# A change to a kernel

A Trainium2 kernel in raw Bass. Each change is traced through the code before it is run; then its result is given, and at the end why.

## The inputs

The reference program's inputs, by name, type and shape:

~~~text
L0_attn_x: float32 [1, 2048, 512]
L0_attn_ln1_g: float32 [512]
L0_attn_ln1_b: float32 [512]
L0_attn_ln2_g: float32 [512]
L0_attn_ln2_b: float32 [512]
L0_attn_tm_g: float32 [512]
L0_attn_tm_b: float32 [512]
L0_attn_time_decay: float32 [512]
L0_attn_time_first: float32 [512]
L0_attn_Wk: float32 [512, 512]
L0_attn_Wv: float32 [512, 512]
L0_attn_Wr: float32 [512, 512]
L0_attn_Wo: float32 [512, 512]
L0_attn_bo: float32 [512]
L0_attn_cm_g: float32 [512]
L0_attn_cm_b: float32 [512]
L0_attn_Wck: float32 [512, 2048]
L0_attn_Wcv: float32 [2048, 512]
L0_attn_Wcr: float32 [512, 512]
L0_ffn_gate_w: float32 [512, 32]
L0_ffn_e_bias: float32 [32]
L0_ffn_Wu: float32 [32, 512, 256]
L0_ffn_Wd: float32 [32, 256, 512]
L0_ffn_Wsu: float32 [512, 1024]
L0_ffn_Wsd: float32 [1024, 512]
~~~

## The kernel

This version passes the check below. Parts that the changes do not touch are left out, as marked.

~~~python
import concourse.bass as bass
from concourse import mybir
from contextlib import ExitStack
F = mybir.dt.float32
R = mybir.dt.float32r
HALF = mybir.dt.float16
I32 = mybir.dt.int32
U32 = mybir.dt.uint32
ALU = mybir.AluOpType
ACT = mybir.ActivationFunctionType
AX = mybir.AxisListType.X
P = 128
T, H = 2048, 512
NT = T // P
# ... lines 15 to 17 left out
C = H // P
# ... lines 19 to 22 left out
E, EI, TOPK, GROUPS = 32, 256, 4, 4
ROUTE_SCALE = 2.5
EPS_OUT, EPS_IN = 1e-5, 1e-12
SLOT_TILES = T * TOPK // P + E
GROUP = 12
GROUP_MUL, GROUP_SHIFT = (1 << 17) // GROUP + 1, 17
PACK = 6
OWNER_BITS = 5
assert E == 1 << OWNER_BITS and SLOT_TILES % GROUP == 0 and GROUP % 4 == 0
assert all(n * GROUP_MUL >> GROUP_SHIFT == n // GROUP and n * GROUP_MUL < 1 << 24 for n in range(SLOT_TILES))
KB = 1024
SBUF0 = 16512
class Steps:
    def __init__(self, engine, sem, base=0):
        self.engine, self.sem, self.base, self.k = engine, sem, base, 0
    def do(self, instruction):
        self.k += 1
        instruction.then_inc(self.sem, 1)
        return self.k
    def sync(self, apart=False):
        (wait_apart if apart else type(self.engine).wait_ge)(self.engine, self.sem, self.base + self.k)
def wait_apart(engine, sem, value):
    engine.wait_ge(sem, value)
    engine.nop(nofuse=True)
def program(nc, a, out, scratch):
    ctx = ExitStack()
    sem_names = {}
    def sem(name):
        if name not in sem_names:
            sem_names[name] = ctx.enter_context(nc.semaphore(name))
        return sem_names[name]
    def at(name, shape, dt, kb):
        return nc.alloc_sbuf_tensor_at(name, shape, dt, offset=SBUF0 + int(kb * KB))
# ... lines 56 to 62 stand in the diff
        share_rows = h_d[:, H:H + E].rearrange("(n p) e -> p n e", p=P)
        shx_rows = shx_d[0:T].rearrange("(b j p) d -> b p j d", j=BT, p=P)
        spare_rows = [m[T:T + 2 * P].rearrange("(n p) (u d) -> p n u d", p=P, u=2) for m in (res_d, shx_d)]
        ident = at("ident", [P, P], F, 200.5)
        onesq = at("onesq", [P, P], F, 201)
        sbc = at("sbc", [P, H], F, 201.5)
        tf = at("tf", [P, C], F, 203.5)
        omtf = at("omtf", [P, C], F, 203.53125)
        ages = at("ages", [P, NT], F, 203.5625)
        mean0 = at("mean0", [P, NT], F, 203.625)
        rstd0 = at("rstd0", [P, NT], F, 203.6875)
        zrow = at("zrow", [P, H], HALF, 203.75)
        nsc = at("nsc", [P, 16, BT], F, 204.75)
        nsci = at("nsci", [P, 2, BT], I32, 205)
        bns = at("bns", [P, BT, 6], F, 205.0625)
        bna = at("bna", [P, BT, 2], F, 205.1875)
        tri = at("tri", [P, P], F, 205.25)
        wck = [at(f"wck_{s}", [P, C, CI], R, 32 * n) for n, s in enumerate(("hi", "lo"))]
        wcr = [at(f"wcr_{s}", [P, C, H], R, 64 + 8 * n) for n, s in enumerate(("hi", "lo"))]
        g1b = at("g1b", [P, 4, H], F, 80)
        tdb = at("tdb", [P, H], F, 88)
        bob = at("bob", [P, H], F, 205.75)
        xb = at("xb", [P, BT, H], F, 92)
        x1 = at("x1", [P, BT, H], F, 100)
        xln = at("xln", [P, BT, H], F, 108)
        dec = at("dec", [P, BT, H], F, 116)
        xlnT = at("xlnT", [P, C, BLK + 1], F, 124)
        mx = at("mx", [P, C, BLK], F, 132.25)
        mixT = [at(f"mixT_{s}", [P, C, BLK], R, 140.25 + 8 * n) for n, s in enumerate(("hi", "lo"))]
        zo = at("zo", [P, 2, H], F, 156.25)
        wr = [at(f"wr_{s}", [P, C, H], R, 160.25 + 8 * n) for n, s in enumerate(("hi", "lo"))]
        raw = at("raw", [P, C * H], F, 176.25)
        stage = at("stage", [P, C, 2, H], R, 184.25)
# ... lines 96 to 104 left out
        hb = at("hb", [P, BT, H], F, 128)
# ... lines 106 to 111 left out
        gwf = at("gwf", [P, C, E], F, 181.5)
        sgT = at("sgT", [E, BLK], F, 182)
        tmp = at("tmp", [P, BT, H], F, 186)
        scores = at("scores", [P, NT, E], F, 194)
        wsu = [at(f"wsu_{s}", [P, C, SI], R, 16 * n) for n, s in enumerate(("hi", "lo"))]
        wsd = [at(f"wsd_{s}", [P, NSI, H], R, 32 + 16 * n) for n, s in enumerate(("hi", "lo"))]
        hTb = at("hTb", [P, 2, 2, C, BLK], R, 64)
        so = at("so", [P, BT, H], F, 112)
        raw3 = [at("raw3a", [P, 2, C * 2 * P], F, 120), at("raw3b", [P, 2, C * 2 * P], F, 96)]
        big = [at(f"big{n}", [P, NT, E], F, kb) for n, kb in enumerate((186, 188, 190, 192, 196, 198))]
        cmp4 = at("cmp4", [P, E, E], F, 186)
        hot_p = at("hot_p", [P, 2, NT, P], HALF, 172.5)
        hot_q = at("hot_q", [P, 2, NT, SLOT_TILES], HALF, 152.5)
        iota_p = at("iota_p", [P, P], F, 180.5)
        iota_q = at("iota_q", [P, SLOT_TILES], F, 181)
        token = at("token", [P, NT], F, 181.375)
        four = at("four", [P, NT], F, 181.4375)
        before = at("before", [P, GROUPS, GROUPS], F, 181.5)
        top8 = at("top8", [P, NT, 8], F, 181.5625)
        ebias = at("ebias", [P, E], F, 182.0625)
        small = at("small", [P, 8, NT * GROUPS], F, 182.1875)
        smi = at("smi", [P, 2, NT * GROUPS], I32, 184.1875)
        slot_i = at("slot_i", [P, TOPK, NT], I32, 184.6875)
        share = at("share", [P, NT, E], F, 158.5)
        ends_i = at("ends_i", [P, E], I32, 185.1875)
        owner_i = at("owner_i", [P, SLOT_TILES], I32, 185.3125)
        passes_i = at("passes_i", [P, 2], I32, 185.6875)
        ids = at("ids", [P, SLOT_TILES], I32, 206.0)
        rows_i = at("rows_i", [P, SLOT_TILES], I32, 206.5)
        spare = at("spare", [P, SLOT_TILES], F, 207)
        hot_f = at("hot_f", [P, NT, SLOT_TILES], HALF, 96)
# ... lines 143 to 149 stand in the diff
        yo = at("yo", [P, YRING, H], F, 14)
        wds = at("wds", [P, 2, 2, EI // P * H], R, 34)
        idc = at("idc", [P, GROUP + 4], I32, 103.5)
        idy = at("idy", [P, GROUP], I32, 103.625)
        last = [at(f"last{n}", [P, 8, NT // 8 * H], F, kb) for n, kb in enumerate((104, 64))]
        bank = [ctx.enter_context(nc.psum_tensor(f"bank{i}", [P, 512], F)) for i in range(8)]
        block = ctx.enter_context(nc.Block())
        RSQRT_STEPS = 3 + 9
        def rsqrt(dve, st, v, y):
            half, t = nsci[:, 0], nsc[:, 15]
            st.do(nc.vector.tensor_scalar(half, v.bitcast(I32), 1, None, ALU.logical_shift_right))
            st.sync()
            st.do(nc.vector.tensor_scalar(nsci[:, 1], half, -1.0, float(0x5F3759DF), ALU.mult, ALU.add))
            st.sync()
            st.do(nc.vector.tensor_copy(y, nsci[:, 1].bitcast(F)))
            for _ in range(3):
                st.sync()
                st.do(nc.vector.scalar_tensor_tensor(out=t, in0=y, scalar=-0.5, in1=y, op0=ALU.mult, op1=ALU.mult))
                st.sync()
                st.do(nc.vector.tensor_tensor(t, t, v, ALU.mult))
                st.sync()
                st.do(nc.vector.scalar_tensor_tensor(out=y, in0=t, scalar=1.5, in1=y, op0=ALU.add, op1=ALU.mult))
            st.sync()
        STATS_STEPS = 2 * BT + 1
        NORM_A = STATS_STEPS + 2 * RSQRT_STEPS + 6
        NORM_B = STATS_STEPS + RSQRT_STEPS + 3 * BT - 1
        S1 = NORM_A + NORM_B
        def stats(dve, st, src, eps):
            for j in range(BT):
                st.do(nc.vector.bn_stats(bns[:, j], src[:, j]))
            st.sync(apart=True)
            for j in range(BT):
                st.do(nc.vector.bn_aggr(bna[:, j], bns[:, j]))
            st.sync()
            st.do(nc.vector.tensor_scalar(nsc[:, 1], bna[:, :, 1], eps, None, ALU.add))
            st.sync()
        def dve_norms_a(dve, b):
# ... lines 187 to 189 left out
            rsqrt(dve, st, nsc[:, 1], nsc[:, 2])
            mean_b, rstd_b = mean0[:, bass.ds(b * BT, BT)], rstd0[:, bass.ds(b * BT, BT)]
            st.do(nc.vector.tensor_scalar(mean_b, bna[:, :, 0], 1.0, None, ALU.mult))
            st.do(nc.vector.tensor_scalar(rstd_b, nsc[:, 2], 1.0, None, ALU.mult))
            st.do(nc.vector.tensor_tensor(nsc[:, 3], nsc[:, 2], nsc[:, 2], ALU.mult))
            st.sync()
            st.do(nc.vector.tensor_tensor(nsc[:, 3], nsc[:, 3], bna[:, :, 1], ALU.mult))
            st.sync()
            st.do(nc.vector.tensor_scalar(nsc[:, 3], nsc[:, 3], EPS_IN, None, ALU.add))
            st.sync()
            rsqrt(dve, st, nsc[:, 3], nsc[:, 4])
            st.do(nc.vector.tensor_tensor(nsc[:, 4], nsc[:, 4], nsc[:, 2], ALU.mult))
            st.sync()
            assert st.k == NORM_A, (st.k, NORM_A)
        def dve_norms_b(dve, b):
            st = Steps(dve, sem("s1_dve"), b * S1 + NORM_A)
            for j in range(BT):
                i = nc.vector.scalar_tensor_tensor(out=x1[:, j], in0=xb[:, j], scalar=bna[:, j, 0:1],
# ... lines 208 to 210 left out
            for j in range(BT):
                st.do(nc.vector.scalar_tensor_tensor(out=x1[:, j], in0=x1[:, j], scalar=nsc[:, 4, j:j + 1],
# ... lines 213 to 215 left out
            rsqrt(dve, st, nsc[:, 1], nsc[:, 2])
            for j in range(BT):
                st.do(nc.vector.scalar_tensor_tensor(out=x1[:, j], in0=x1[:, j], scalar=bna[:, j, 0:1],
# ... lines 219 to 221 left out
            for j in range(BT):
                nc.vector.scalar_tensor_tensor(out=xln[:, j], in0=x1[:, j], scalar=nsc[:, 2, j:j + 1],
# ... lines 224 to 313 left out
        def stage1_gpsimd(pool):
# ... lines 315 to 322 left out
            nc.gpsimd.iota(ages[:], [[-P, NT]], base=T - 1, channel_multiplier=-1,
# ... lines 324 to 373 left out
                for c in range(C):
                    i = nc.tensor.matmul(bank[4][:, h:h + 1], pv[:, c, h * P:(h + 1) * P], onesq[:, 0:1],
                                         start=c == 0, stop=c == C - 1)
            i.then_inc(sem("vm_in"), 1)
        def pe_row(pe):
            pe.wait_ge(sem("vmb_in"), C)
            pe.wait_ge(sem("wo_in"), 16)
            for h in range(C):
                i = nc.tensor.matmul(bank[5][:], vmb[:, h], wo[:, h], start=h == 0, stop=h == C - 1)
            i.then_inc(sem("srow_in"), 1)
        def stage1_tensor(pe):
            pe.sem_inc(sem("m_done"), 1)
            pe.wait_ge(sem("cst"), 5)
            for c in range(C):
                nc.tensor.matmul(bank[c][:], zrow[:, 0:P], zrow[:], start=True, stop=False)
            with pe.Fori(0, NB - 1) as b:
                pe_block1(pe, b)
            pe_block1(pe, NB - 1, last=True)
        def split_product(dst, lhs, rhs, n):
            parts = [(0, 0), (0, 1), (1, 0)]
            for c in range(n):
                for k, (l, r) in enumerate(parts):
                    i = nc.tensor.matmul(dst, lhs(l, c), rhs(r, c), start=c == 0 and k == 0,
                                         stop=c == n - 1 and k == 2)
            return i
        def vec(name):
            return a[name].partition_broadcast(P)
        x_rows = a["L0_attn_x"][0].rearrange("(b j p) d -> b p j d", j=BT, p=P)
        wck_rows = a["L0_attn_Wck"].rearrange("(c p) n -> c p n", p=P)
# ... lines 403 to 408 stand in the diff
                sp.dma_start(g1b[:, n], vec(f"L0_attn_{v}")).then_inc(sem("par_in"), 16)
            sp.dma_start(tdb[:], vec("L0_attn_time_decay")).then_inc(sem("par_in"), 16)
            sp.dma_start(bob[:], vec("L0_attn_bo")).then_inc(sem("par_in"), 16)
            sp.dma_start(tf[:], a["L0_attn_time_first"].rearrange("(c p) -> p c", p=P),
                         allow_slow_non_contiguous=True).then_inc(sem("par_in"), 16)
            sp.dma_start(raw[:].rearrange("p (c n) -> p c n", c=C), square("L0_attn_Wr")).then_inc(sem("raw_in"), 16)
            for name, credit in (("x_free", 1), ("xt_free", 1), ("xt_in", 2), ("z_free", 2), ("zo_st0", 16),
                                 ("zo_st1", 16), ("wst", 16)):
                sp.sem_inc(sem(name), credit)
            sp.wait_ge(sem("wlo"), 1)
            sp.dma_start(raw[:], wck_rows[0]).then_inc(sem("raw_in"), 16)
            sync_tokens(sp, 1)
            with sp.Fori(0, NB - 2) as b:
                sync_block1(sp, b, tokens=True)
            sync_block1(sp, NB - 2)
            sync_block1(sp, NB - 1, last=True)
        def sync_tokens(sp, b):
            wait_apart(sp, sem("x_free"), b + 1)
            sp.dma_start(xb[:], x_rows[bass.ds(b, 1)].rearrange("a p j d -> p (a j) d")).then_inc(sem("x_in"), 16)
        def sync_block1(sp, b, tokens=False, last=False):
            wait_apart(sp, sem("wlo"), 2 * b + 2)
            sp.dma_start(raw[:].rearrange("p (c n) -> p c n", c=C),
                         wcv_rows[bass.ds(b, 1)].rearrange("a p c n -> p (a c) n")).then_inc(sem("raw_in"), 16)
            if tokens:
                sync_tokens(sp, b + 2)
            if last:
                sync_squares(sp)
            wait_apart(sp, sem("wlo"), 2 * b + 3)
            if not last:
                sp.dma_start(raw[:], wck_rows[bass.ds(b + 1, 1)].rearrange("a p n -> p (a n)")).then_inc(sem("raw_in"), 16)
            if last:
                store_wcv(sp, b)
                sync_ahead(sp)
            for j in range(BT):
                wait_apart(sp, sem("z_free"), b * BT + j + 3)
                sp.dma_start(z_d[bass.ds((b * BT + j) * P, P)], zo[:, j % 2]).then_inc(sem(f"zo_st{j % 2}"), 16)
                if j == 1 and not last:
                    store_wcv(sp, b)
        def store_wcv(sp, b):
            sp.dma_start(wcv_d[bass.ds(b * C, C)].rearrange("c p m -> p c m"),
                         stage[:].bitcast(F).rearrange("p c s n -> p c (s n)")).then_inc(sem("wst"), 16)
        def sync_squares(sp):
            sp.wait_ge(sem("xln_in"), NB * BT)
            sp.dma_start(wv[:], square("L0_attn_Wv")).then_inc(sem("wv_in"), 16)
            sp.wait_ge(sem("dec_in"), NB * BT)
            sp.dma_start(wo[:], square("L0_attn_Wo")).then_inc(sem("wo_in"), 16)
        def sync_ahead(sp):
            sp.wait_ge(sem("m_fin"), 1)
            sp.dma_start(f1[:, 0], x_rows[0]).then_inc(sem("x2_in"), 16)
            sp.wait_ge(sem("xt_free"), NB + 1)
            sp.wait_ge(sem("zo_st0"), 32 + 16)
            sp.wait_ge(sem("zo_st1"), 32 + 16)
            sp.dma_start(f2[:], z_rows[0]).then_inc(sem("zl_in"), 16)
            sp.dma_start(raw[:].rearrange("p (c n) -> p c n", c=C), square("L0_attn_Wcr")).then_inc(sem("raw_in"), 16)
            for n, v in enumerate(("ln2_g", "ln2_b", "cm_g", "cm_b")):
                sp.dma_start(g2b[:, n], vec(f"L0_attn_{v}")).then_inc(sem("par2_in"), 16)
            sp.wait_ge(sem("x2_in"), 16)
# ... lines 466 to 471 stand in the diff
            st = Steps(dve, sem("front_dve"), b * FRONT)
            wait_apart(dve, sem("x2_in"), 16 * b + 16)
            if not isinstance(b, int):
                wait_apart(dve, sem("ht_st"), 16 * C * (b - 1) + 16)
                wait_apart(dve, sem("lg_in"), b - 1)
            for j in range(BT):
                st.do(nc.vector.tensor_scalar(tmp[:, j], xx(b, j), mean0[:, bass.ds(b * BT + j, 1)],
                                              rstd0[:, bass.ds(b * BT + j, 1)], ALU.subtract, ALU.mult))
            return st
        def dve_front(dve, b, st=None):
            if st is None:
                st = dve_front_x(dve, b)
            for j in range(BT):
                dve.wait_ge(sem("zs_in"), b * BT + j + 1)
                st.do(nc.vector.tensor_tensor(f2[:, j], f2[:, j], sbc[:], ALU.mult))
            st.sync()
            for j in range(BT):
                st.do(nc.vector.tensor_tensor(f2[:, j], f2[:, j], tmp[:, j], ALU.add))
            st.sync()
            for j in range(BT):
                st.do(nc.vector.tensor_tensor(xx(b, j), xx(b, j), f2[:, j], ALU.add))
            for n in (0, 2):
                stats(dve, st, f2, EPS_IN)
                rsqrt(dve, st, nsc[:, 1], nsc[:, 2])
                for j in range(BT):
                    st.do(nc.vector.scalar_tensor_tensor(out=f2[:, j], in0=f2[:, j], scalar=bna[:, j, 0:1],
                                                         in1=g2b[:, n], op0=ALU.subtract, op1=ALU.mult))
                st.sync()
                for j in range(BT):
                    i = nc.vector.scalar_tensor_tensor(out=f2[:, j], in0=f2[:, j], scalar=nsc[:, 2, j:j + 1],
                                                       in1=g2b[:, n + 1], op0=ALU.mult, op1=ALU.add)
                    st.do(i) if n == 0 else i.then_inc(sem("xc_in"), 1)
                if n == 0:
                    st.sync()
            dve.wait_ge(sem("xc_in"), b * BT + BT)
            assert st.k == FRONT, (st.k, FRONT)
        def dve_lo_xc(dve, b):
            for c in range(C):
                dve.wait_ge(sem("hiT_in"), b * C + c + 1)
                nc.vector.tensor_tensor(xcT[1][:, c, 1:BLK + 1], bank[6 + c % 2][:], xcT[0][:, c, 1:BLK + 1],
                                        ALU.subtract).then_inc(sem("loT_in"), 1)
        def dve_tail_a(dve, b):
            dve.wait_ge(sem("vc_done"), 2 + NCI * (b + 1))
            dve.wait_ge(sem("h_st"), 16 * b + 16)
            for j in range(BT):
                nc.vector.tensor_tensor(hb[:, j], rc[:, j], bank[j][:], ALU.mult).then_inc(sem("u_in"), 1)
        def dve_tail_b(dve, b):
            st = Steps(dve, sem("tail_dve"), b * TAIL)
            dve.wait_ge(sem("u_in"), 4 + b * BT + BT)
            for j in range(BT):
                nc.vector.tensor_tensor(xx(b, j), xx(b, j), hb[:, j], ALU.add).then_inc(sem("xp_in"), 1)
            wait_apart(dve, sem("xp_in"), b * BT + BT)
# ... lines 524 to 530 stand in the diff
        def dve_lo_h(dve, b):
            for c in range(C):
                dve.wait_ge(sem("hiTH_in"), b * C + c + 1)
                nc.vector.tensor_tensor(hT[c][:, 1], bank[6 + c % 2][:], hT[c][:, 0],
                                        ALU.subtract).then_inc(sem("loTH_in"), 1)
        def stage2_vector(dve, front):
            dve.wait_ge(sem("par2_in"), 16 * 4)
            dve_front(dve, 0, front)
            dve.wait_ge(sem("z_in"), NB * BT)
            for s in range(2):
                nc.vector.memset(xcT[s][:, :, 0:1].bitcast(F), 0.0).then_inc(sem("carry2"), 1)
            dve_lo_xc(dve, 0)
            dve.wait_ge(sem("gwhi"), 1)
            nc.vector.tensor_tensor(gw[1][:], gwf[:], gw[0][:], ALU.subtract).then_inc(sem("gwlo"), 1)
            dve_front(dve, 1)
            with dve.Fori(1, NB - 1) as b:
                dve_lo_xc(dve, b)
                dve_tail_a(dve, b - 1)
                dve_tail_b(dve, b - 1)
                dve_lo_h(dve, b - 1)
                dve_front(dve, b + 1)
            dve_lo_xc(dve, NB - 1)
            dve_tail_a(dve, NB - 2)
            dve_tail_b(dve, NB - 2)
            dve_lo_h(dve, NB - 2)
            lo3(dve, nc.vector, *ORDER3[:3])
            dve_tail_a(dve, NB - 1)
            lo3(dve, nc.vector, ORDER3[3])
            dve_tail_b(dve, NB - 1)
# ... lines 560 to 580 left out
        def act_inner(act, n, i, router=None):
            act.wait_ge(sem("kc_in"), n + 1)
            act.wait_ge(sem("klo_in"), n + 1)
            nc.scalar.activation(ra[:, i % 2], bank[4 + i % 2][:], ACT.Relu).then_inc(sem("kc_free"), 1)
# ... lines 585 to 619 left out
        def stage2_scalar(act):
            act.wait_ge(sem("gwf_in"), 16)
            nc.scalar.activation(gw[0][:], gwf[:], ACT.Copy).then_inc(sem("gwhi"), 1)
# ... lines 623 to 652 left out
        def pe_turn_norm(pe, b, c):
            if c >= 2:
                pe.wait_ge(sem("loTH_in"), 8 + b * C + c - 1)
            for j in range(BT):
                m = nc.tensor.transpose(bank[6 + c % 2][:, j * P:(j + 1) * P], hb[:, j, c * P:(c + 1) * P], ident[:])
# ... lines 658 to 726 left out
        def sp_tail2(sp, b):
# ... lines 728 to 731 left out
            sp.dma_start(h_rows[bass.ds(b, 1)].rearrange("a p j d -> p (a j) d"), hb[:]).then_inc(sem("h_st"), 16)
# ... lines 733 to 737 left out
        def sp_block2(sp, b, first=False, last=False):
            def ring(i):
                n = b * NCI + i
                if not (first and i < 4):
                    wait_apart(sp, sem("vc_done"), n - 1)
                sp.dma_start(vring[:, i % 4].bitcast(F), wcv_d[i]).then_inc(sem(f"vr_in{i % 4}"), 16)
            if not last:
                wait_apart(sp, sem("trT_in"), b * C + C)
                sp.dma_start(f2[:], z_rows[bass.ds(b + 1, 1)].rearrange("a p j d -> p (a j) d")).then_inc(sem("zl_in"), 16)
            for i in range(4):
                ring(i)
            if not first:
                sp_tail2(sp, b - 1)
                if not last:
                    wait_apart(sp, sem("xp_st"), 16 * b)
                    sp.dma_start(f1[:, bass.ds((b + 1) & 1, 1)].rearrange("p a j d -> p (a j) d"),
                                 x_rows[bass.ds(b + 1, 1)].rearrange("a p j d -> p (a j) d")).then_inc(sem("x2_in"), 16)
            ring(4)
            if not first:
                sp_hT(sp, b - 1)
            for i in range(5, NCI):
                ring(i)
        def stage2_sync(sp):
            for name, credit in (("u_in", 4), ("h_st", 16), ("kc_free", 2), ("klo_in", 2), ("vc_done", 2),
                                 ("loTH_in", 8), ("ht_st", 16),
                                 ("bs_st", 16), ("xt4", 2), ("u4", 2), ("r4", 2), ("at4", 2), ("al4", 2),
                                 ("d4", 2), ("y4", 2)):
                sp.sem_inc(sem(name), credit)
            sp.wait_ge(sem("cst"), 5)
            for n in range(2):
                for u in range(2):
# ... lines 769 to 775 stand in the diff
            sp.wait_ge(sem("wst"), 16 * NB + 16)
            sp_block2(sp, 0, first=True)
            with sp.Fori(1, NB - 1) as b:
                sp_block2(sp, b)
            sp_block2(sp, NB - 1, last=True)
        N3 = NB * NCI
        BETWEEN_AT = 2
        def pe_block3(pe, b, router=False, between=None):
            pe.wait_ge(sem("hb_in"), 16 * b + 16)
            def down(i):
                if i == 0:
                    if b == 0:
                        pe.wait_ge(sem("u_in"), NB * BT + 4)
                    else:
                        pe.wait_ge(sem("sh_in"), b * BT)
                pe.wait_ge(sem(f"wsd_lo{i // 4}"), i % 4 // 2 + 1)
                pe_inner_down(pe, N3 + b * NSI + i, i, NSI - 1, lambda s: wsd[s][:, i])
            rhs = lambda s, c: hTb[:, bass.ds(b & 1, 1), s, c].rearrange("p a t -> p (a t)")
            def up(i):
                pe.wait_ge(sem(f"wsu_lo{i // 4}"), i % 4 // 2 + 1)
                pe_inner_up(pe, N3 + b * NSI + i, i, wsu, rhs)
            for i in range(NSI):
                pe_inner(pe, NB - 1, i, N3 + b * NSI + i, up, down, router, NB * BT)
                if i == BETWEEN_AT and between:
                    between(pe)
            down(NSI - 2)
            down(NSI - 1)
        def pe_counts(pe):
            pe.wait_ge(sem("sel_in"), 1)
# ... lines 805 to 824 left out
        def act_hi3(act, *parts):
            for which, k in parts:
                act.wait_ge(sem(f"raw3_in{k % 2}"), 32 * (k // 2) + 32)
# ... lines 828 to 852 left out
                act_block3(act, b)
        def pool_numbers(pool):
            pool.wait_ge(sem("sc_in"), NB)
            nc.gpsimd.iota(iota_p[:], [[1, P]], base=0, channel_multiplier=0, allow_small_or_imprecise_dtypes=True)
            nc.gpsimd.iota(iota_q[:], [[1, SLOT_TILES]], base=0, channel_multiplier=0, allow_small_or_imprecise_dtypes=True)
            nc.gpsimd.iota(token[:], [[P, NT]], base=1, channel_multiplier=1, allow_small_or_imprecise_dtypes=True)
            nc.gpsimd.iota(four[:], [[TOPK, NT]], base=0, channel_multiplier=0, allow_small_or_imprecise_dtypes=True)
            nc.gpsimd.iota(spare[:], [[0, SLOT_TILES // 2], [P, 2]], base=T + 1, channel_multiplier=1,
                           allow_small_or_imprecise_dtypes=True)
            nc.gpsimd.memset(before[:], 1.0).then_inc(sem("num_in"), 1)
            pool.wait_ge(sem("num_in"), 1)
            nc.gpsimd.affine_select(out=before[:], in_=before[:], compare_op=ALU.is_gt, fill=0.0, base=0,
                                    pattern=[[1, GROUPS], [-1, GROUPS]], channel_multiplier=0).then_inc(sem("num_in"), 1)
        def pool_block3(pool, b, first=False, last=False):
            for i in range(NSI):
                pool_inner(pool, N3 + b * NSI + i, i)
                if first and i < 4:
                    lo3(pool, nc.gpsimd, ORDER3[4 + i])
                if first and i == TH_AT + 2:
                    pool_numbers(pool)
            if last:
                first_gathers(pool)
        def stage3_gpsimd(pool):
            pool_block3(pool, 0, first=True)
            with pool.Fori(1, NB - 1) as b:
                pool_block3(pool, b)
            pool_block3(pool, NB - 1, last=True)
        def sp_raw3(sp, k):
            if k >= 2:
# ... lines 882 to 894 stand in the diff
            sp.dma_start(wd4[:, s].rearrange("p (c n) -> p c n", n=H),
                         wd_rows[bass.ds(e, 1)].rearrange("a p c i -> p (a c) i")).then_inc(sem(f"w4_in{s}"), 16)
        def landed(sp, r, s):
            wait_apart(sp, sem(f"w4_in{s}"), 32 * r + 32)
            sp.sem_inc(sem("win"), 1)
        def first_experts(sp):
            sp.wait_ge(sem("wsu_lo1"), 2)
            sp.wait_ge(sem("wsd_lo1"), 2)
            sp.wait_ge(sem("lg_in"), NB)
            for s in range(4):
                load(sp, s, s)
        def stage3_sync(sp):
            sp.wait_ge(sem("trT_in"), NB * C)
            sp_raw3(sp, 0)
            sp_raw3(sp, 1)
            sp.wait_ge(sem("ht_st"), 16 * C + 16)
            sp.wait_ge(sem("rcp_in"), NB * BT)
            sp_hTb(sp, 0)
            sp_raw3(sp, 2)
            sp_raw3(sp, 3)
            sp.wait_ge(sem("hb_in"), 16)
            sp.wait_ge(sem("vc_done"), 2 + N3)
            sp_hTb(sp, 1)
            sp_tail2(sp, NB - 1)
            sp_hT(sp, NB - 1)
            sp.wait_ge(sem("sc_in"), NB)
            sp.dma_start(ebias[:], a["L0_ffn_e_bias"].partition_broadcast(P)).then_inc(sem("eb_in"), 16)
            for b in range(NB):
                if b + 2 < NB:
                    sp.wait_ge(sem("kc_in"), N3 + (b + 1) * NSI)
                    sp.wait_ge(sem("hb_in"), 16 * (b + 2))
                    if b + 2 == NB - 1:
                        sp.wait_ge(sem("ht_st"), 16 * C * NB + 16)
                    sp_hTb(sp, b + 2)
                if b == 1:
                    first_experts(sp)
                if b == 1:
                    sp.wait_ge(sem("share_in"), 1)
                    sp.wait_ge(sem("h_st"), 16 * NB + 16)
                    sp.dma_start(share_rows, share[:]).then_inc(sem("share_st"), 16)
                if b == 2:
                    for s in range(3):
                        landed(sp, 0, s)
                sp.wait_ge(sem("sh_in"), (b + 1) * BT)
                sp.dma_start(shx_rows[b], so[:]).then_inc(sem("bs_st"), 16)
        def routing_vector(dve):
            st = Steps(dve, sem("route"))
            v = nc.vector
            def run(instruction):
                st.do(instruction)
                st.sync()
            tt = lambda o, x, y, op: run(v.tensor_tensor(o, x, y, op))
            dve.wait_ge(sem("eb_in"), 16)
            dve.wait_ge(sem("num_in"), 2)
            sfc, wa, wb, sel, wc, wd = (m[:] for m in big)
            sc = scores[:]
            per_tile = lambda m: m.unsqueeze(2).to_broadcast([P, NT, E])
            tt(sfc, sc, ebias[:].unsqueeze(1).to_broadcast([P, NT, E]), ALU.add)
            g8 = sfc.rearrange("p n (g k) -> p (n g) k", k=8)
            hi, lo = (m.rearrange("p n e -> p (n e)")[:, 0:256].rearrange("p (g k) -> p g k", k=4) for m in (wa, wb))
            t, u = (m.rearrange("p n e -> p (n e)")[:, 256:384].rearrange("p (g k) -> p g k", k=2) for m in (wa, wb))
            tt(hi, g8[:, :, 0:4], g8[:, :, 4:8], ALU.max)
            tt(lo, g8[:, :, 0:4], g8[:, :, 4:8], ALU.min)
            for w in (2, 1):
                a0, a1, b0, b1 = hi[:, :, 0:w], hi[:, :, w:2 * w], lo[:, :, 0:w], lo[:, :, w:2 * w]
                tt(t[:, :, 0:w], a0, a1, ALU.min)
                tt(u[:, :, 0:w], b0, b1, ALU.max)
                tt(a0, a0, a1, ALU.max)
                tt(b0, t[:, :, 0:w], u[:, :, 0:w], ALU.max)
            gs = small[:, 0].rearrange("p (n g) -> p n g", g=GROUPS)
            tt(gs, hi[:, :, 0].rearrange("p (n g) -> p n g", g=GROUPS), lo[:, :, 0].rearrange("p (n g) -> p n g", g=GROUPS), ALU.add)
            shape4 = [P, NT, GROUPS, GROUPS]
# ... lines 967 to 1003 left out
            v.tensor_scalar(share[:], wa, ROUTE_SCALE, None, ALU.mult).then_inc(sem("share_in"), 1)
# ... lines 1005 to 1096 left out
        def x_count(i, t):
            return 16 * (GROUP // XRING) * i + 16 * (t // XRING) + 16
# ... lines 1099 to 1102 left out
        def stage4_tensor(pe):
            def tin(i, t, u):
                s = t % XRING
                pe.wait_ge(sem(f"xg_in{s}"), x_count(i, t))
                pe.wait_ge(sem("xt4"), GROUP * i + t + 1)
                for c in range(C):
                    m = nc.tensor.transpose(bank[u][:, c * P:(c + 1) * P], xg[s][:, c * P:(c + 1) * P], ident[:])
                m.then_inc(sem("t4"), 1)
            def up(g, u, e):
                pe.wait_ge(sem("win"), e + 1)
                pe.wait_ge(sem("xt4"), g + 3)
                pe.wait_ge(sem("r4"), g + 1)
                for c in range(C):
                    m = nc.tensor.matmul(bank[2 + u][:, 0:EI], xT4[:, u, c * P:(c + 1) * P],
                                         slot_of(wu4[:, :, c * EI:(c + 1) * EI], e), start=c == 0, stop=c == C - 1)
                m.then_inc(sem("u4"), 1)
            def turn(g, u):
                pe.wait_ge(sem("s4"), g + 1)
                pe.wait_ge(sem("al4"), g + 1)
                for c in range(EI // P):
                    m = nc.tensor.transpose(bank[4 + u][:, c * P:(c + 1) * P], a4[:, u, c * P:(c + 1) * P], ident[:])
                m.then_inc(sem("at4"), 1)
            def down(g, u):
# ... lines 1126 to 1128 left out
                split_product(bank[6 + u][:], lambda s, c: aT4[:, u, s, c * P:(c + 1) * P],
                              lambda s, c: wds[:, u, s, c * H:(c + 1) * H], EI // P).then_inc(sem("d4"), 1)
            def step(i, t, u, e):
                g = GROUP * i + t
                up(g, u, e)
                tin(i, t + 1, 1 - u)
                down(g - 1, 1 - u)
                turn(g, u)
            pe.wait_ge(sem("sh_in"), NB * BT)
            pe.wait_ge(sem("owner_in"), 1)
            passes = passes_of(pe)
            tin(0, 0, 0)
            up(0, 0, first_owners(pe, 1)[0])
            tin(0, 1, 1)
            turn(0, 0)
            with pe.Fori(0, PASSES - 1) as i, pe.If(i < passes):
                for k, e in owners(pe, GROUP * i + 1):
                    step(i, 1 + k, (1 + k) % 2, e)
            rest = GROUP * passes
            last = rest + GROUP - 1
            for k, e in owners(pe, rest + 1, GROUP - 1):
                if k < GROUP - 2:
                    step(passes, 1 + k, (1 + k) % 2, e)
            up(last, 1, e)
            down(last - 1, 0)
            turn(last, 1)
            down(last, 1)
        def stage4_scalar(act):
            def x_in(g, u):
                act.wait_ge(sem("t4"), g + 1)
                act.wait_ge(sem("u4"), g + 1)
                nc.scalar.activation(xT4[:, u], bank[u][:], ACT.Copy).then_inc(sem("xt4"), 1)
# ... lines 1161 to 1167 stand in the diff
                nc.scalar.activation(aT4[:, u, 0], bank[4 + u][:, 0:EI], ACT.Copy).then_inc(sem("ah4"), 1)
            def w_hi(g, u, e):
                act.wait_ge(sem("d4"), g + 1)
                wait_apart(act, sem("win"), e + 1)
                nc.scalar.activation(wds[:, u, 0], slot_of(wd4, e), ACT.Copy).then_inc(sem("wh4"), 1)
            def take_y(i, t, u, e, first=False):
                g = GROUP * i + t
                act.wait_ge(sem("d4"), g + 3)
                if not first:
                    act.wait_ge(sem(f"y_st{u}"), (g - u) * 8 - 8 * YRING + 16)
                nc.scalar.activation(yo[:, t % YRING], bank[6 + u][:], ACT.Copy,
                                     scale=xg[t % XRING][:, bass.ds(H + e, 1)]).then_inc(sem("y4"), 1)
            def step(i, t, before, e, more=True, first=False):
                g, u = GROUP * i + t, t % 2
                a_hi(g - 1, 1 - u)
                w_hi(g, u, e)
                relu(g, u)
                if more:
                    x_in(g + 1, 1 - u)
                take_y(i, t - 1, 1 - u, before, first)
            act.wait_ge(sem("vc_done"), 2 + N4)
            act.wait_ge(sem("owner_in"), 1)
            passes = passes_of(act)
            early = first_owners(act, YRING + 1)
            w_hi(0, 0, early[0])
            x_in(0, 0)
            relu(0, 0)
            x_in(1, 1)
            for t in range(1, YRING + 1):
# ... lines 1197 to 1205 left out
        def stage4_vector(dve):
            def square4(g, u):
                dve.wait_ge(sem("r4"), g + 3)
                nc.vector.tensor_tensor(a4[:, u], a4[:, u], a4[:, u], ALU.mult).then_inc(sem("s4"), 1)
            def a_lo(g, u):
                dve.wait_ge(sem("ah4"), g + 1)
                nc.vector.tensor_tensor(aT4[:, u, 1], bank[4 + u][:, 0:EI], aT4[:, u, 0],
                                        ALU.subtract).then_inc(sem("al4"), 1)
            def w_lo(g, u, e):
                dve.wait_ge(sem("wh4"), g + 1)
                nc.vector.tensor_tensor(wds[:, u, 1], slot_of(wd4, e), wds[:, u, 0], ALU.subtract).then_inc(sem("wl4"), 1)
            def step(g, u, e):
                a_lo(g - 1, 1 - u)
                square4(g, u)
                w_lo(g, u, e)
            dve.wait_ge(sem("owner_in"), 1)
            passes = passes_of(dve)
            w_lo(0, 0, first_owners(dve, 1)[0])
            square4(0, 0)
            with dve.Fori(0, PASSES - 1) as i, dve.If(i < passes):
                for k, e in owners(dve, GROUP * i + 1):
                    step(GROUP * i + 1 + k, (1 + k) % 2, e)
            rest = GROUP * passes
            last = rest + GROUP - 1
            for k, e in owners(dve, rest + 1, GROUP - 1):
                step(rest + 1 + k, (1 + k) % 2, e)
            a_lo(last, 1)
        HALF_PASS = GROUP // 2
        def gather(pool, t, col):
            pool.indirect_dma_start(out=xg[t % XRING][:], out_offset=None, in_=h_d,
                                    in_offset=bass.IndirectOffsetOnAxis(ap=idc[:, col:col + 1].bitcast(U32), axis=0)
                                    ).then_inc(sem(f"xg_in{t % XRING}"), 16)
        def first_gathers(pool):
            pool.wait_ge(sem("ids_in"), 1)
            nc.gpsimd.tensor_copy(idc[:, GROUP:GROUP + 4], ids[:, 0:4]).then_inc(sem("idc_in"), 1)
            nc.gpsimd.tensor_copy(idc[:, 0:HALF_PASS], ids[:, 4:4 + HALF_PASS]).then_inc(sem("idc_in"), 1)
            wait_apart(pool, sem("idc_in"), 2)
            pool.wait_ge(sem("h_st"), 16 * NB + 16)
            pool.wait_ge(sem("share_st"), 16)
            gather(pool, 0, GROUP)
            gather(pool, 1, GROUP + 1)
        def stage4_gpsimd(pool):
            def add_rows(i, k):
                g = GROUP * i + k
                wait_apart(pool, sem("y4"), g + 3)
                u = k % 2
                if not isinstance(g, int) or g > 1:
                    wait_apart(pool, sem(f"y_st{u}"), (g - u) * 8)
                pool.indirect_dma_start(out=(res_d, shx_d)[u], out_offset=bass.IndirectOffsetOnAxis(ap=idy[:, k:k + 1].bitcast(U32), axis=0),
                                        in_=yo[:, k % YRING], in_offset=None, compute_op=ALU.add).then_inc(sem(f"y_st{u}"), 16)
            def fetch(i, k):
                wait_apart(pool, sem("y4"), GROUP * i + k + 4 - XRING + 3)
                gather(pool, k + 4, k)
            def slab(tile, of, name, at, n, first, counted):
                nc.gpsimd.tensor_copy(tile[:, at:at + n], of[:, bass.ds(first, n)]).then_inc(sem(name), 1)
                wait_apart(pool, sem(name), counted)
            def second_half(i, n):
                for s in range(XRING):
                    wait_apart(pool, sem(f"xg_in{s}"), x_count(i, s))
                slab(idc, ids, "idc_in", HALF_PASS, n, GROUP * i + 4 + HALF_PASS, 2 * i + 3)
                slab(idy, rows_i, "idy_in", HALF_PASS, HALF_PASS, GROUP * i + HALF_PASS, 2 * i + 2)
            def next_first_half(i):
                for t in range(4, 4 + HALF_PASS):
                    wait_apart(pool, sem(f"xg_in{t % XRING}"), x_count(i, t))
                slab(idc, ids, "idc_in", 0, HALF_PASS, GROUP * i + GROUP + 4, 2 * i + 4)
                slab(idy, rows_i, "idy_in", 0, HALF_PASS, GROUP * i + GROUP, 2 * i + 3)
            def whole_pass(i):
                for k in range(GROUP):
                    if k == HALF_PASS - 1:
                        second_half(i, HALF_PASS)
                    if k == HALF_PASS + 2:
# ... lines 1277 to 1309 left out
        def stage5_sync(sp):
# ... lines 1311 to 1313 left out
            for n in range(PARTS):
                for to, rows in zip(last, (res_d, shx_d)):
                    sp.dma_start(to[:, n], part_rows(rows[0:T])[:, n]).then_inc(sem(f"last_in{n}"), 16)
# ... lines 1317 to 1358 left out
def kernel(**inputs):
# ... lines 1360 to 1369 left out
    out = nc.dram_tensor("out", (1, T, H), _mybir.dt.float32, kind="ExternalOutput").ap()
# ... lines 1371 to 1373 left out
~~~

## The check

Each version is built for the chip and then run in the instruction-level simulator with its race detector on. The run must end, and the outputs must be finite and agree with the reference within bounds. A version can fail by a data race, a semaphore race, a deadlock, NaN or inf, wrong values, a read of memory that it has not written, or a refusal by the build. The simulator fills memory that was never written with NaN and refuses most reads of bytes that still belong to an earlier tile.

## Change 1, to the kernel above

~~~diff
--- before.py
+++ after.py
@@ -56,7 +56,7 @@
     with ctx:
         z_d = scratch("z_d", [T, H])
         wcv_d = scratch("wcv_d", [NCI, P, 2 * H])
-        h_d = scratch("h_d", [T, H + E])
+        h_d = scratch("h_d", [T, H + 2 * E])
         hT_d = scratch("hT_d", [NB, P, 2, C, BLK])
         res_d, shx_d = (scratch(name, [T + 2 * P, H]) for name in ("res_d", "shx_d"))
         z_rows, xp_rows, h_rows = (m.rearrange("(b j p) d -> b p j d", j=BT, p=P) for m in (z_d, res_d[0:T], h_d[:, 0:H]))
@@ -143,7 +143,7 @@
         wu4 = at("wu4", [P, 4, C * EI], F, 120)
         wd4 = at("wd4", [P, 4, EI // P * H], F, 136)
         XRING, YRING = 6, 4
-        xg = [at(f"xg{n}", [P, H + E], F, 2.125 * n + (96 if n < 3 else 64)) for n in range(XRING)]
+        xg = [at(f"xg{n}", [P, H + 2 * E], F, 2.25 * n + (96 if n < 3 else 64)) for n in range(XRING)]
         xT4 = at("xT4", [P, 2, C * P], F, 0)
         a4 = at("a4", [P, 2, EI], F, 8)
         aT4 = at("aT4", [P, 2, 2, EI], R, 10)
@@ -403,6 +403,8 @@
         wcv_rows = a["L0_attn_Wcv"].rearrange("(g c p) n -> g p c n", c=C, p=P)
         def square(name):
             return a[name].rearrange("(c p) n -> p c n", p=P)
+        def spread(name):
+            return a[name].rearrange("(p c) n -> p c n", p=P)
         def stage1_sync(sp):
             sp.dma_start(xb[:], x_rows[0]).then_inc(sem("x_in"), 16)
             for n, v in enumerate(("ln1_g", "ln1_b", "tm_g", "tm_b")):
@@ -466,6 +468,8 @@
             sp.dma_start(f1[:, 1], x_rows[1]).then_inc(sem("x2_in"), 16)
         TH_AT = 3
         FRONT, TAIL = 4 * BT + 2 * (STATS_STEPS + RSQRT_STEPS) + 3 * BT, STATS_STEPS + RSQRT_STEPS
+        def interleaved(m):
+            return m.rearrange("p (q c) -> p c q", c=C)
         def xx(b, j):
             return f1[:, bass.ds(b & 1, 1), j].rearrange("p a d -> p (a d)")
         def dve_front_x(dve, b):
@@ -524,7 +528,7 @@
             stats(dve, st, f1[:, bass.ds(b & 1, 1)].rearrange("p a j d -> p (a j) d"), EPS_OUT)
             rsqrt(dve, st, nsc[:, 1], nsc[:, 2])
             for j in range(BT):
-                nc.vector.tensor_scalar(hb[:, j], xx(b, j), bna[:, j, 0:1], nsc[:, 2, j:j + 1],
+                nc.vector.tensor_scalar(hb[:, j].rearrange("p (c q) -> p c q", c=C), interleaved(xx(b, j)), bna[:, j, 0:1], nsc[:, 2, j:j + 1],
                                         ALU.subtract, ALU.mult).then_inc(sem("h_in"), 1)
             dve.wait_ge(sem("h_in"), b * BT + BT)
             assert st.k == TAIL, (st.k, TAIL)
@@ -769,7 +773,7 @@
                     for rows in spare_rows:
                         sp.dma_start(rows[:, n, u], zrow[:].bitcast(F)).then_inc(sem("spare_st"), 16)
             sp.wait_ge(sem("wlo"), 2 * NB + 2)
-            sp.dma_start(gwf[:], square("L0_ffn_gate_w")).then_inc(sem("gwf_in"), 16)
+            sp.dma_start(gwf[:], spread("L0_ffn_gate_w")).then_inc(sem("gwf_in"), 16)
             sp.wait_ge(sem("zo_st0"), 32 * NB + 16)
             sp.wait_ge(sem("zo_st1"), 32 * NB + 16)
             sp.wait_ge(sem("sbc_in"), 1)
@@ -882,13 +886,13 @@
                 sp.wait_ge(sem("wsu_lo0"), k - 1)
                 sp.wait_ge(sem("wsd_lo0"), k - 1)
             sp.dma_start(raw3[k % 2][:, 0].rearrange("p (c n) -> p c n", c=C),
-                         square("L0_ffn_Wsu")[:, :, 2 * k * P:2 * (k + 1) * P]).then_inc(sem(f"raw3_in{k % 2}"), 16)
+                         spread("L0_ffn_Wsu")[:, :, 2 * k * P:2 * (k + 1) * P]).then_inc(sem(f"raw3_in{k % 2}"), 16)
             sp.dma_start(raw3[k % 2][:, 1].rearrange("p (c n) -> p c n", c=2),
                          square("L0_ffn_Wsd")[:, 2 * k:2 * k + 2]).then_inc(sem(f"raw3_in{k % 2}"), 16)
         def sp_hTb(sp, b):
             sp.dma_start(hTb[:, b % 2].bitcast(F), hT_d[b]).then_inc(sem("hb_in"), 16)
-        wu_rows = a["L0_ffn_Wu"].rearrange("e (c p) i -> e p c i", p=P)
-        wd_rows = a["L0_ffn_Wd"].rearrange("e (c p) i -> e p c i", p=P)
+        wu_rows = a["L0_ffn_Wu"].rearrange("e (p c) i -> e p c i", p=P)
+        wd_rows = a["L0_ffn_Wd"].rearrange("e (p c) i -> e p c i", p=P)
         def load(sp, e, s):
             sp.dma_start(wu4[:, s].rearrange("p (c n) -> p c n", c=C),
                          wu_rows[bass.ds(e, 1)].rearrange("a p c i -> p (a c) i")).then_inc(sem(f"w4_in{s}"), 16)
@@ -1161,7 +1165,8 @@
             def relu(g, u):
                 act.wait_ge(sem("u4"), g + 3)
                 act.wait_ge(sem("at4"), g + 1)
-                nc.scalar.activation(a4[:, u], bank[2 + u][:, 0:EI], ACT.Relu).then_inc(sem("r4"), 1)
+                nc.scalar.activation(a4[:, u].rearrange("t (c p) -> t c p", p=P),
+                                     bank[2 + u][:, 0:EI].rearrange("t (p c) -> t c p", p=P), ACT.Relu).then_inc(sem("r4"), 1)
             def a_hi(g, u):
                 act.wait_ge(sem("at4"), g + 3)
                 act.wait_ge(sem("d4"), g + 1)
~~~

### Trace

1. The hunks, in order.
- `h_d` grows from `[T, H + E]` (544 columns) to `[T, H + 2 * E]` (576 columns).
- `xg[n]` grows to 576 columns with pitch 2.25 KiB.
- `spread` is a new row view, "(p c) n -> p c n".
- `interleaved` is a new column view, "p (q c) -> p c q".
- The norm that writes `hb[:, j]` now permutes its columns. Semaphore `h_in` is unchanged.
- `gwf` is loaded through `spread`.
- The `Wsu` half of `raw3` is loaded through `spread`; the `Wsd` half stays `square`.
- `wu_rows` and `wd_rows` become "e (p c) i".
- `relu` writes `a4[:, u]` from `bank[2 + u]` with columns permuted. `r4` is unchanged.

2. Is the feature permutation one consistent map? In `hb[:, j].rearrange("p (c q) -> p c q", c=C)` against `interleaved(xx(b, j))`, C = 4. Column c*128+q of `hb` receives feature 4q+c, so column 0 holds feature 0, column 1 feature 4, column 128 feature 1 and column 511 feature 511. `pe_turn_norm` transposes `hb[:, j, c * P:(c + 1) * P]`, so partition q of chunk c holds feature 4q+c. `spread` puts row 4p+c at partition p, chunk c. For `gwf`, chunk 0 partition 5 is row 20, the feature in that transposed chunk. The two sides contract over the same index.

3. Do the other readers of `h` agree? `h_rows` stores `hb` into columns 0..511 of `h_d` in permuted order. `tin` transposes `xg[s][:, c * P:(c + 1) * P]`, giving feature 4q+c on partition q. `wu_rows` with "(p c)" over 512 rows gives row 4p+c in chunk c. `up` multiplies chunk c by `wu4[:, :, c * EI:(c + 1) * EI]`, so it agrees. The shared path loads `hT_d` and multiplies with `wsu`, whose raw rows are also spread. Its output columns are the natural range `2 * k * P:2 * (k + 1) * P`, so `square("L0_ffn_Wsd")` remains the right partner.

4. Could the residual be disturbed? `dve_tail_b` adds `hb` to `xx(b, j)` before the norm, while `hb` holds the natural-order product from `dve_tail_a`. The `u_in` and `xp_in` waits precede the norm. The permuted values overwrite `hb` later, and the residual is in `f1`, which is read only by the norm. The residual keeps natural order.

5. Is the expert's inner permutation consistent? EI = 256, so `bank[2 + u][:, 0:EI].rearrange("t (p c) -> t c p", p=P)` has c = 2 and p = 128. Column c*128+p of `a4` takes hidden feature 2p+c. Column 0 is feature 0, column 1 is feature 2 and column 128 is feature 1. `square4` works elementwise. `turn` puts column c*128+p on partition p of chunk c. `wd_rows` places row 2p+c at partition p, chunk c, and `down` pairs `aT4[..., c * P:...]` with `wds[..., c * H:...]`. Values agree, and the output columns stay natural.

6. Are the new operands legal? The vector instruction reads SBUF fp32 with inner step 4 and writes contiguous runs; both operands have 128 partitions from dim 0 and 512 elements. The scalars keep their `[P, 1]` form. The activation reads PSUM fp32 at step 2 within 1 KiB of one bank and writes SBUF. The Trainium skill's "PSUM — Partial Sum Buffer" page says a non-contiguous pattern costs speed for matmuls, and it lets ScalarE read at element-aligned addresses. The DMA views move row order to the DRAM side; dim 0 on SBUF still names partitions. Nothing in these shapes is refused.

7. Do the larger `xg` tiles hit something new? Each is 576*4 = 2304 bytes, or 2.25 KiB. n = 0, 1, 2 start at 96, 98.25 and 100.5 and end at 102.75, below `idc` at 103.5. n = 3, 4, 5 start at 70.75, 73 and 75.25 and end at 77.5, inside `hTb`'s 64..80 range and below 80. The old tiles already crossed both `hTb` slots and `s` halves: old xg5 was 74.625..76.75, over the s boundary at 76. The first two gathers sit over `raw3b` and `hot_f`, as their old places did. The starts of gathers 2 to 5 are in omitted lines. No newly covered tenant appears among printed allocations.

8. Do semaphores shift? Every changed DMA and compute instruction keeps its single increment. `load` still gives 16+16 on `w4_in{s}`, and `landed` waits for `32 * r + 32`. `TAIL` is unchanged because the norm still uses `h_in`. No count moves.

9. Who writes `h_d` columns 544..575? Writers printed: `h_rows`, from `h_d[:, 0:H]`, covers 0..511; `share_rows = h_d[:, H:H + E]`, stored from `share`, covers 512..543. The view lines limit any store through these names to those columns. No hunk adds a store for the last 32 columns, 128 bytes in each row. The left-out lines are unchanged and were written when 544 columns existed.

10. Who reads them? `gather` uses `in_=h_d` whole with `out=xg[t % XRING][:]`, 576 columns each. First trip: `first_gathers` waits `h_st` at 16*8+16 = 144 and `share_st` at 16, then gather 0 moves 128 rows of 2304 bytes, the last 128 of each unwritten. The waits cover the two writers, not the pad. A middle trip through `fetch` and the last pass repeat it.

11. Do those bytes reach arithmetic? `tin` reads 0..511. `take_y` reads column H+e with e at most 31, so at most 543. The pad values stay in `xg` columns 544..575 and do not reach `out`. The values would thus be right if the copy itself were allowed. The kernel zeroes `spare_rows`, rows T..T+255 of `res_d` and `shx_d`, although `rows[0:T]` is all that stage 5 reads, so unwritten DRAM was kept away from DMAs there. Those DMAs accumulate, while this one only copies; that limits the comparison.

12. Weighing. The permutations, operands, placement and counts close. One fault stands, the same on every schedule: the first gather reads 128 unwritten bytes per row of `h_d`, NaN-filled in the simulator, which the check names as a failure. The remaining doubt is whether a plain copy into unused columns is caught; if not, the version passes with right values. The forecast is a stop at that gather for reading memory never written, with NaN on the way as the nearest alternative.

Verdict before the run: it reads memory that it has not written, or goes out of bounds (chance of passing: 40 in 100).

### Result

The version produced NaN or inf.

~~~text
NonfiniteError: h_d has 4096 nan elements, 5.555555555555555% of the runs that the gather moves
~~~

## Trying a fix

Steps 9 and 10 found it: nothing writes `h_d` columns 544..575. The message's 4096 NaN elements are 128 rows times 32 columns, and 5.555 percent is 32/576. A repair has to fill those columns before `first_gathers`; zeros from `zrow` keep the wider rows.

~~~diff
--- before.py
+++ after.py
@@ -62,4 +62,5 @@
         z_rows, xp_rows, h_rows = (m.rearrange("(b j p) d -> b p j d", j=BT, p=P) for m in (z_d, res_d[0:T], h_d[:, 0:H]))
         share_rows = h_d[:, H:H + E].rearrange("(n p) e -> p n e", p=P)
+        pad_rows = h_d[:, H + E:H + 2 * E].rearrange("(n p) e -> p n e", p=P)
         shx_rows = shx_d[0:T].rearrange("(b j p) d -> b p j d", j=BT, p=P)
         spare_rows = [m[T:T + 2 * P].rearrange("(n p) (u d) -> p n u d", p=P, u=2) for m in (res_d, shx_d)]
@@ -937,4 +938,7 @@
                     sp.wait_ge(sem("h_st"), 16 * NB + 16)
                     sp.dma_start(share_rows, share[:]).then_inc(sem("share_st"), 16)
+                    for n in range(2):
+                        sp.dma_start(pad_rows[:, n * NT // 2:(n + 1) * NT // 2],
+                                     zrow[:].bitcast(F).rearrange("p (n e) -> p n e", e=E)).then_inc(sem("pad_st"), 16)
                 if b == 2:
                     for s in range(3):
@@ -1248,4 +1252,5 @@
             pool.wait_ge(sem("h_st"), 16 * NB + 16)
             pool.wait_ge(sem("share_st"), 16)
+            pool.wait_ge(sem("pad_st"), 32)
             gather(pool, 0, GROUP)
             gather(pool, 1, GROUP + 1)
~~~

Each half of the pad is 8 tiles of 32 floats, 256 per partition, exactly `zrow` viewed as F. Two stores give `pad_st` 32, and `first_gathers` waits for all of it, so every gather reads written rows. The new semaphore shifts no old count. The remaining risks are a left-out tenant over `zrow` by that time and a fault in stage 4, which the first gather hid; the printed placements and permutations speak against both. Chance of passing: 86 in 100.

The patched version passed the check.

The run bears the cause out: with `pad_rows` stored, the gathers pass and stage 4 ends within bounds, though the patched version was not run on a chip. The patch removes the copy of unwritten columns that the check refuses and keeps the 576-column rows. The words "A repair has to fill those columns" are too strict: a gather that moves only the 544 written columns would not read the pad either, though no such version was run. It gives up little: two more stores, a further wait before the first gather, and `zrow` must still hold written, finite values in stage 3. No run tested the `pad_st` wait alone.

## Why change 1 failed

The rule comes from the check and the message: memory never written holds NaN, and a gather that moves NaN is refused, whether or not anything computes on it. Before the change the row had 544 columns, all written by the two stores.

On a chip the printed code shows no harm: `tin` reads columns 0 to 511 and `take_y` column `H + e`, at most 543 for an owner below `E`. Stale bits would only be copied into unused `xg` columns. Only the checker objects; a chip run was not run.

The trace in hindsight. The forecast had the place and the cause right; the class reported was NaN, which step 12 gave as the nearest alternative, and not the verdict's read of unwritten memory. Steps 9 and 10 decided it.

Step 10, "16*8+16 = 144": `xb` spans 92 to 100 KiB, so BT is 4, NB is 4 and the value is 80. Step 7, "`hTb`'s 64..80 range": it is 32 KiB, 64 to 96. "The old tiles already crossed both `hTb` slots": slot 1 starts at 80, and the old tiles end at 76.75. "s boundary at 76": it is 72. Step 4, "read only by the norm": `dve_front` and `dve_tail_b` also read `xx(b, j)`.

Step 7 left the later gathers' starts to omitted lines; the patched version passed with the larger `xg` tiles where the change put them. The failing run settles step 12's doubt: this gather is caught, although it only copies the unused NaN columns.

To carry over. When a DRAM row is padded and a gather moves whole rows, list the stores by column and check that they cover the new width, even if nothing computes on the pad.
